# Moving cutoff, index-conversion and window-flag work from the vector to the scalar engine, doubling the scalar-issued row fetches, and adding one gather buffer to the edge pipeline

A Trainium2 kernel in raw Bass, reviewed for correctness before it was run.

## The reference

~~~python
import numpy as np
import jax
import jax.numpy as jnp
def _softmax(x, axis=-1):
    return jax.nn.softmax(x, axis=axis)
def _gelu(x):
    return jax.nn.gelu(x, approximate=True)
def _silu(x):
    return jax.nn.silu(x)
def _sigmoid(x):
    return jax.nn.sigmoid(x)
def _layernorm(x, axis=-1, eps=1e-05):
    m = jnp.mean(x, axis=axis, keepdims=True)
    v = jnp.var(x, axis=axis, keepdims=True)
    return (x - m) / jnp.sqrt(v + eps)
def _scatter_add(tgt, idx, src, axis=0):
    return tgt.at[idx].add(src)
def _segment_sum(src, seg, n):
    return jax.ops.segment_sum(src, seg, n)
kernel_name = 'mk_gnn_preln_d1_gnn_r8_529638'
def setup_inputs(seed: int=0):
    np.random.seed(seed)
    _w = jnp.asarray
    def _rec_inputs():
        import jax
        import jax.numpy as jnp
        _gk = jax.random.key(seed)
        x = -0.0003713 + 1 * jax.random.normal(jax.random.fold_in(_gk, 1), (12500, 128), jnp.float32)
        _s = jax.random.randint(jax.random.fold_in(_gk, 2), (100000,), 0, 12500, jnp.int32)
        _d = jax.random.randint(jax.random.fold_in(_gk, 3), (100000,), 0, 12500, jnp.int32)
        _loop = jnp.arange(12500, dtype=jnp.int32)
        src = jnp.concatenate([_s, _d, _loop])
        dst = jnp.concatenate([_d, _s, _loop])
        _o = jnp.argsort(dst, stable=True)
        src = src[_o]
        dst = dst[_o]
        edge_attr_50 = 0.000152336 + 1.00009 * jax.random.normal(jax.random.fold_in(_gk, 11), (212500, 50), jnp.float32)
        edge_weight = jax.random.uniform(jax.random.fold_in(_gk, 13), (212500,), jnp.float32, 0.0, 0.999998)
        return (x, src, dst, edge_attr_50, edge_weight)
    x, src, dst, edge_attr_50, edge_weight = _rec_inputs()
    def _L0_gnn_setup():
        import jax, jax.numpy as jnp
        import numpy as np
        PI = float(np.pi)
        SHIFT = float(np.log(2.0))
        CUTOFF = 10.0
        N_NODES = 12500
        N_EDGES = 80000
        HIDDEN = 128
        NFILT = 128
        NGAUSS = 50
        def ssp(x):
            return jax.nn.softplus(x) - SHIFT
        key = jax.random.key(seed)
        ks = jax.random.split(key, 12)
        x = jax.random.normal(ks[0], (N_NODES, HIDDEN), dtype=jnp.float32)
        edge_index = jax.random.randint(ks[1], (2, N_EDGES), 0, N_NODES, dtype=jnp.int64)
        edge_weight = jax.random.uniform(ks[2], (N_EDGES,), dtype=jnp.float32)
        edge_attr = jax.random.normal(ks[3], (N_EDGES, NGAUSS), dtype=jnp.float32)
        def xav(k, shape):
            fan_in, fan_out = (shape[0], shape[1])
            lim = np.sqrt(6.0 / (fan_in + fan_out))
            return jax.random.uniform(k, shape, dtype=jnp.float32, minval=-lim, maxval=lim)
        mlp_w1 = xav(ks[4], (NGAUSS, NFILT))
        mlp_b1 = jnp.zeros((NFILT,), dtype=jnp.float32)
        mlp_w2 = xav(ks[5], (NFILT, NFILT))
        mlp_b2 = jnp.zeros((NFILT,), dtype=jnp.float32)
        lin1_w = xav(ks[6], (HIDDEN, NFILT))
        lin2_w = xav(ks[7], (NFILT, HIDDEN))
        lin2_b = jnp.zeros((HIDDEN,), dtype=jnp.float32)
        lin_w = xav(ks[8], (HIDDEN, HIDDEN))
        lin_b = jnp.zeros((HIDDEN,), dtype=jnp.float32)
        return {'x': x, 'edge_index': edge_index, 'edge_weight': edge_weight, 'edge_attr': edge_attr, 'mlp_w1': mlp_w1, 'mlp_b1': mlp_b1, 'mlp_w2': mlp_w2, 'mlp_b2': mlp_b2, 'lin1_w': lin1_w, 'lin2_w': lin2_w, 'lin2_b': lin2_b, 'lin_w': lin_w, 'lin_b': lin_b}
    _L0_gnn_all = _L0_gnn_setup()
    _L0_gnn_in = {k: v for k, v in _L0_gnn_all.items() if k in ('mlp_w1', 'mlp_b1', 'mlp_w2', 'mlp_b2', 'lin1_w', 'lin2_w', 'lin2_b', 'lin_w', 'lin_b')}
    del _L0_gnn_all
    return {'x': x, 'src': src, 'dst': dst, 'edge_attr_50': edge_attr_50, 'edge_weight': edge_weight, 'L0_gnn_mlp_w1': _L0_gnn_in['mlp_w1'], 'L0_gnn_mlp_b1': _L0_gnn_in['mlp_b1'], 'L0_gnn_mlp_w2': _L0_gnn_in['mlp_w2'], 'L0_gnn_mlp_b2': _L0_gnn_in['mlp_b2'], 'L0_gnn_lin1_w': _L0_gnn_in['lin1_w'], 'L0_gnn_lin2_w': _L0_gnn_in['lin2_w'], 'L0_gnn_lin2_b': _L0_gnn_in['lin2_b'], 'L0_gnn_lin_w': _L0_gnn_in['lin_w'], 'L0_gnn_lin_b': _L0_gnn_in['lin_b']}
def reference(x, src, dst, edge_attr_50, edge_weight, L0_gnn_mlp_w1, L0_gnn_mlp_b1, L0_gnn_mlp_w2, L0_gnn_mlp_b2, L0_gnn_lin1_w, L0_gnn_lin2_w, L0_gnn_lin2_b, L0_gnn_lin_w, L0_gnn_lin_b):
    import jax
    import jax.numpy as jnp
    def _L0_gnn_ref(x, edge_index, edge_weight, edge_attr, mlp_w1, mlp_b1, mlp_w2, mlp_b2, lin1_w, lin2_w, lin2_b, lin_w, lin_b):
        import jax, jax.numpy as jnp
        import numpy as np
        PI = float(np.pi)
        SHIFT = float(np.log(2.0))
        CUTOFF = 10.0
        N_NODES = 12500
        N_EDGES = 80000
        HIDDEN = 128
        NFILT = 128
        NGAUSS = 50
        def ssp(x):
            return jax.nn.softplus(x) - SHIFT
        C = 0.5 * (jnp.cos(edge_weight * PI / CUTOFF) + 1.0)
        h = ssp(edge_attr @ mlp_w1 + mlp_b1)
        W = (h @ mlp_w2 + mlp_b2) * C[:, None]
        xp = x @ lin1_w
        src, dst = (edge_index[0], edge_index[1])
        msg = xp[src] * W
        agg = jax.ops.segment_sum(msg, dst, num_segments=x.shape[0])
        out = agg @ lin2_w + lin2_b
        out = ssp(out)
        out = out @ lin_w + lin_b
        return out
    edge_index = jnp.stack([src, dst])
    h = jnp.maximum(_layernorm(x, axis=-1), 0.0)
    x = x + _L0_gnn_ref(h, edge_index, edge_weight, edge_attr_50, L0_gnn_mlp_w1, L0_gnn_mlp_b1, L0_gnn_mlp_w2, L0_gnn_mlp_b2, L0_gnn_lin1_w, L0_gnn_lin2_w, L0_gnn_lin2_b, L0_gnn_lin_w, L0_gnn_lin_b)
    return x
_drawn_inputs = setup_inputs
def setup_inputs(seed=0):
    import zlib
    import numpy as np
    out = dict(_drawn_inputs(seed))
    spreads = {'L0_gnn_mlp_b1': (0.0, 0.1),
     'L0_gnn_mlp_b2': (0.0, 0.1),
     'L0_gnn_lin2_b': (0.0, 0.1),
     'L0_gnn_lin_b': (0.0, 0.1)}
    factors = {'edge_weight': 8.0}
    for name, (base, spread) in spreads.items():
        noise = np.random.default_rng([zlib.crc32(name.encode()), seed]).standard_normal(out[name].shape)
        drawn = base * np.exp(spread * noise) if base else spread * noise
        out[name] = jnp.asarray(drawn.astype(out[name].dtype))
    for name, factor in factors.items():
        out[name] = (out[name] * factor).astype(out[name].dtype)
    return out
~~~

## The kernel before

This version passed the check below.

Parts that the change does not touch are left out, as marked.

~~~python
import numpy as np
import concourse.bass as bass
from concourse import mybir
from contextlib import ExitStack
NODES = 12500
EDGES = 212500
D = 128
NG = 50
TILE = 128
NT = -(-EDGES // TILE)
QT = 4
QE = QT * TILE
NQ = -(-NT // QT)
WIN = 64
WIDE = 512
NWIDE = -(-NODES // WIDE)
CHQ = 4
ODD = 64
NCH = -(-NQ // CHQ)
LN2 = float(np.log(2.0))
CLAMP = 40.0
EPS = 1e-5
MAGIC = 12582912.0
NNC = -(-NODES // 512)
FULL = (NODES // 512) * 512
PER = FULL // TILE
NR = 16
NPC = NNC + NR
NPT = NPC * QT
# ... lines 30 to 33 left out
STEPS = NQ + 10
FLAG_STEP = 18
Y_POOL = 3
NFL = -(-NT // 512)
AT_STEP = {starts(c): c for c in range(NNC)}
SHORT = NNC - 2
def at_step(first, short):
    return {starts(c) + (short if c == SHORT else first): c for c in range(NNC)}
CLAMP_STEP, LOG_STEP, PLUS_STEP = at_step(1, 0), at_step(1, 1), at_step(2, 1)
LAST_STEP, ADD_STEP = at_step(3, 1), at_step(4, 2)
def quad(q):
    t0 = q * QT
    n = min(QT, NT - t0)
    last = min(TILE, EDGES - (t0 + n - 1) * TILE)
    return t0, n, last
ROWS = 32
NH = (NCH - 3 - 2) * ROWS // TILE
HQ = {18 + (j + 1) * TILE * CHQ // ROWS: j for j in range(NH) if 18 + (j + 1) * TILE * CHQ // ROWS < NQ - 2}
HQ[NQ - 1] = len(HQ)
HAND = sorted(HQ)
NH = len(HAND)
END = (NH - 1) * TILE + quad(NQ - 1)[2]
PAIR_ROWS = 8
FIRST = 8
NA = (NQ - 12 - FIRST) // 2 * PAIR_ROWS // TILE
AQ = {FIRST + (j + 1) * TILE * 2 // PAIR_ROWS + 4: j for j in range(NA)}
A_HAND = sorted(AQ)
def gnn_kernel(nc, x, src_t, dst_t, dbase, ew_t, attr_t, w1, b1, w2, b2, lin1, lin2, lin2b, lin, linb, eye, win, due,
               one, zero, src_h, src_a, out):
    f32, bf16, i32 = mybir.dt.float32, mybir.dt.bfloat16, mybir.dt.int32
    ALU = mybir.AluOpType
    ACT = mybir.ActivationFunctionType
    XG_N, TB_N, X1_N, OH_N = 26, 4, 4, 2
    ST_N, XR_N = 6, 4
    AT_N = 3
    HT_N = 3
    HA_N = 2
    xp = nc.dram_tensor("xp_scratch", (NODES, D), f32, kind="Internal").ap()
    ctx = ExitStack()
    with ctx:
        def sb(name, shape, dt=f32):
            return ctx.enter_context(nc.sbuf_tensor(name, shape, dt))
        def ps(name):
            return ctx.enter_context(nc.psum_tensor(name, [128, 512], f32))
        def sem(name):
            return ctx.enter_context(nc.semaphore(name))
        AG = sb("AG", [128, NWIDE * WIDE])
        XR = [sb(f"XR{i}", [128, 512]) for i in range(XR_N)]
        IX = sb("IX", [128, NT], i32)
        DI = sb("DI", [128, NT], i32)
        REL = sb("REL", [128, NT])
        CC = sb("CC", [128, NT])
        CK = sb("CK", [128, NT])
        BI = sb("BI", [128, NQ], i32)
        BF = sb("BF", [128, NQ])
        FM = sb("FM", [1, 2])
        TF = sb("TF", [128, 512])
        DUE = TF[0:1, 0:NQ]
# ... lines 92 to 96 left out
        EYE = sb("EYE", [D, D])
        WI = sb("WI", [128, WIDE])
        B3 = sb("B3", [128, 2])
        ones = sb("ones", [128, 128], bf16)
        SCR = sb("SCR", [128, max(-(-NT // 2), NPT * 6)])
        ST = SCR[:, 0:NPT * 6].rearrange("p (t s) -> p t s", s=6)
        VB = SCR[:, 0:-(-NT // 2)].bitcast(bf16)[:, 0:NT]
        FT = sb("FT", [1, NT], i32)
        FL = sb("FL", [1, 1], i32)
# ... lines 106 to 108 left out
        BPB = sb("BPB", [128, 2, 512], bf16)
        BP = [BPB[:, i, :] for i in range(2)]
        BR = sb("BR", [128, 2, 2, D])
        AT = [sb(f"AT{i}", [ODD + NG + 1, CHQ // 2 * QE]) for i in range(AT_N)]
        TB = [sb(f"TB{i}", [128, 512]) for i in range(TB_N)]
        XG = [sb(f"XG{i}", [128, 512]) for i in range(XG_N)]
        OH = [sb(f"OH{i}", [128, 2 * QT, WIN]) for i in range(OH_N)]
        HALF = sb("HALF", [128, 1])
        SI = sb("SI", [NH, TILE], i32)
        SA = sb("SA", [NA, TILE], i32)
        HT = [sb(f"HT{i}", [128, D]) for i in range(HT_N)]
        HA = [sb(f"HA{i}", [128, D]) for i in range(HA_N)]
        MV = sb("MV", [128, NPT, 2])
        RV = sb("RV", [128, NPT])
        RS = sb("RS", [128, NPT])
        RT = sb("RT", [128, NPT])
        PX = [ps(f"PX{i}") for i in range(X1_N)]
        PW = [ps(f"PW{i}") for i in range(2)]
        PA = ps("PA")
        PF = ps("PF")
        PN = PW + [PA, PX[3]]
        ZT = [sb(f"ZT{i}", [128, 512]) for i in range(3)]
        STG = [XG[NR + i] for i in range(ST_N)]
        s_wt = sem("s_wt")
        s_tb = sem("s_tb")
        s_bs = sem("s_bs")
        s_b3 = sem("s_b3")
        s_i0 = sem("s_i0")
        s_ix = sem("s_ix")
        s_dx = sem("s_dx")
        s_xn = [sem(f"s_xn{i}") for i in range(14)]
        s_v = sem("s_v")
        s_bp = sem("s_bp")
        s_cw = sem("s_cw")
        s_cst = sem("s_cst")
        s_sin = sem("s_sin")
        s_mv = sem("s_mv")
        s_sub = sem("s_sub")
        s_ms = sem("s_ms")
        s_nw = sem("s_nw")
        s_st = sem("s_st")
        s_mn = sem("s_mn")
# ... lines 151 to 156 left out
        s_xs = [sem(f"s_xs{i}") for i in range(ST_N)]
        s_at = [sem(f"s_at{i}") for i in range(AT_N)]
        s_x1 = sem("s_x1")
        s_ex = sem("s_ex")
# ... lines 161 to 163 left out
        s_oh = sem("s_oh")
        s_g = [sem(f"s_g{i}") for i in range(XG_N)]
        s_m = sem("s_m")
        s_ab = sem("s_ab")
# ... lines 168 to 194 left out
        WP = PA[:, 2 * WIN:3 * WIN]
# ... lines 196 to 217 left out
        XL = [0, 1] + list(range(2, NNC, 2)) + [NNC]
        BATCHES = [0, 2, 6, 10, 14, 18, 22, NNC] + list(range(NNC + 4, NPC, 4)) + [NPC]
# ... lines 220 to 231 left out
        def _(e):
            e.dma_start(IX[:, 0:NR * QT], src_t[:, 0:NR * QT]).then_inc(s_i0, 16)
            for j in range(len(XL) - 1):
                c0, c1 = XL[j], min(XL[j + 1], FULL // 512)
                if c0 < c1:
                    e.dma_start(AG[:, c0 * 512:c1 * 512].rearrange("p (t d) -> p t d", d=D),
                                X3[:, c0 * QT:c1 * QT, :]).then_inc(s_xn[j], 16)
                if XL[j + 1] == NNC:
                    for o, m in parts(NNC - 1):
# ... lines 241 to 244 left out
            def keep(c):
# ... lines 246 to 250 left out
                else:
                    for o, m in parts(c):
                        e.dma_start(xp[FULL + o:FULL + o + m, :], slot[0:m, o:o + D]).then_inc(done, 16)
            tables = [(CC[:, :], ew_t, s_tb), (IX[:, NR * QT:], src_t[:, NR * QT:], s_ix),
                      (B3[:, 0:1], lin2b.rearrange("(p a) -> p a", a=1), s_bs),
# ... lines 256 to 271 left out
            def load(k):
                if k >= AT_N:
                    e.wait_ge(s_x1, min(NQ, (k - AT_N + 1) * CHQ))
                for r in range(2):
                    A = AT[k % AT_N][ODD * r:ODD * r + NG, :]
                    if k < NCH - 1:
                        e.dma_start(A.rearrange("p (j e) -> p j e", e=QE),
                                    attr_t[:, k * CHQ * QE:(k + 1) * CHQ * QE].rearrange(
                                        "p (j r e) -> p r j e", r=2, e=QE)[:, r]).then_inc(s_at[k % AT_N], 16)
                    else:
                        for j in range(CHQ // 2):
                            e0 = (k * CHQ + 2 * j + r) * QE
                            w = min(QE, EDGES - e0)
                            e.dma_start(A[:, j * QE:j * QE + w], attr_t[:, e0:e0 + w]).then_inc(s_at[k % AT_N], 16)
            load(0)
            e.wait_ge(s_sub, NNC)
# ... lines 288 to 312 left out
            e.dma_start(SI[:, :], src_h).then_inc(s_si, 16)
            e.dma_start(SA[:, :], src_a).then_inc(s_sa, 16)
            e.wait_ge(s_si, 16)
            for i in range(ST_N):
                n = len(range(i, NNC, ST_N))
                e.wait_ge(s_xs[i], 16 * n + (16 if (NNC - 1) % ST_N == i else 0))
            def fetch(a, b):
                n = a
                while n < b:
# ... lines 322 to 328 left out
                    for i, v in enumerate(at):
                        e.dma_start(HT[j % HT_N][p + i:p + i + 1, :], xp[bass.ds(v, 1), :]).then_inc(s_r[j % HT_N], 16)
                    n += m
            c = r = 0
# ... lines 333 to 346 left out
            for i in range(XR_N):
                n = len(range(i, NNC, XR_N))
                e.wait_ge(s_out[i], 16 * n + (16 if (NNC - 1) % XR_N == i and NODES % TILE else 0))
        @block.gpsimd
        def _(e):
# ... lines 352 to 362 left out
            for q in range(NR, NQ):
                t0, n, last = quad(q)
                if q >= XG_N:
                    e.wait_ge(s_sc, q - XG_N + 1)
                for k in range(n):
                    if k == 0 and q in HQ or k == 1 and q in AQ:
                        continue
                    p = last if k == n - 1 else TILE
                    e.indirect_dma_start(XG[q % XG_N][0:p, k * D:(k + 1) * D], None, xp,
                                         bass.IndirectOffsetOnAxis(ap=IX[0:p, t0 + k:t0 + k + 1], axis=0)
                                         ).then_inc(s_g[q % XG_N], 16)
        @block.scalar
        def _(e):
            def rstd(b):
# ... lines 377 to 379 left out
                e.wait_ge(s_rl, b + 1)
                e.activation(RS[:, t0:t1], RV[:, t0:t1], ACT.Exp, scale=-0.5).then_inc(s_rs, 1)
            e.preload_act_table_set("natural_log_exp_and_others")
            def carry(c):
# ... lines 384 to 386 left out
                    e.wait_ge(s_xs[c % ST_N], 16 * (c // ST_N))
                to = STG[c % ST_N] if c < NNC else XG[c - NNC]
                for k, (o, m) in enumerate(parts(c)):
                    ins = e.activation(to[0:m, o:o + D], PN[c % 4][0:m, o:o + D], ACT.Copy,
                                       scale=RS[0:m, QT * c + k:QT * c + k + 1])
                ins.then_inc(s_xe, 1)
            def cutoff():
                e.wait_ge(s_b3, 1)
                for k in range(3):
                    row = slice(32 * k, 32 * k + 1)
                    e.activation(BP[0][row, :].rearrange("p (n d) -> p n d", d=D),
                                 B16[k][row, 0:1, :].to_broadcast([1, QT, D]), ACT.Copy).then_inc(s_bq, 1)
                    e.activation(BP[1][row, 0:D], B16[k][row, 1, :], ACT.Copy).then_inc(s_bq, 1)
                e.wait_ge(s_cst, 1)
                e.wait_ge(s_cw, 1)
                e.activation(CK[:, :], CK[:, :], ACT.Sin, scale=float(np.pi)).then_inc(s_sin, 1)
                e.wait_ge(s_sin, 1)
                e.activation(CK[:, :], CK[:, :], ACT.Square).then_inc(s_sin, 1)
                e.wait_ge(s_sin, 2)
                e.activation(CC[:, :], CK[:, :], ACT.Copy, scale=-1.0, bias=1.0).then_inc(s_sin, 1)
                e.preload_act_table_set("natural_log_exp_and_others")
            for c in range(NPC + 3):
                if c == NNC + 5:
                    cutoff()
                for b in range(len(BATCHES) - 1):
                    if c == BATCHES[b + 1] - 1:
                        rstd(b)
                if c < NPC:
                    w = parts(c)[-1][0] + parts(c)[-1][1]
                    e.wait_ge(s_ce, c + 1)
                    if c >= 3:
                        e.wait_ge(s_pp, c - 2)
                    e.activation(ZT[c % 3][:, 0:w], PX[c % 3][:, 0:w], ACT.Relu).then_inc(s_re, 1)
                if 0 <= c - 3 < NPC:
                    carry(c - 3)
            def fetch(n):
                j, p = n // TILE, n % TILE
                if j >= NA:
                    return
                if n == 0:
                    e.wait_ge(s_sa, 16)
                    for i in range(ST_N):
                        m = len(range(i, NNC, ST_N))
                        e.wait_ge(s_xs[i], 16 * m + (16 if (NNC - 1) % ST_N == i else 0))
                if p == 0 and j >= HA_N:
                    e.wait_ge(s_sc, A_HAND[j - HA_N] + 1)
                _, at = nc.values_load_multi_w_load_instructions(
                    SA[j:j + 1, p:p + PAIR_ROWS], engines=[mybir.EngineType.Activation], min_val=0, max_val=NODES - 1,
                    skip_runtime_bounds_check_because="src holds node numbers, which are below NODES")
                for i, v in enumerate(at):
                    e.dma_start(HA[j % HA_N][p + i:p + i + 1, :], xp[bass.ds(v, 1), :]).then_inc(s_ra[j % HA_N], 16)
            for i in range(STEPS):
                q = i
                if q < NQ:
                    t0, n, last = quad(q)
                    w = (n - 1) * TILE + last
                    T = TB[q % TB_N]
                    e.wait_ge(s_x1, q + 1)
                    if q >= TB_N:
                        e.wait_ge(s_w, q - TB_N + 1)
                    e.activation(T[:, 0:w], PX[q % X1_N][:, 0:w], ACT.Abs).then_inc(s_ab, 1)
                    e.wait_ge(s_ab, q + 1)
                    e.activation(T[:, 0:w], T[:, 0:w], ACT.Exp, scale=-1.0).then_inc(s_ex, 1)
                    e.wait_ge(s_ex, q + 1)
                    e.activation(T[:, 0:w], T[:, 0:w], ACT.Ln, scale=0.5, bias=HALF[:, :]).then_inc(s_ln, 1)
                if i >= FIRST and (i - FIRST) % 2 == 0:
                    fetch((i - FIRST) // 2 * PAIR_ROWS)
                if i in LOG_STEP:
                    c = LOG_STEP[i]
                    n0, w, _ = nodes(c)
                    e.wait_ge(s_fc, c + 1)
                    e.activation(TF[:, 0:w], TF[:, 0:w], ACT.Exp).then_inc(s_fx, 1)
                    e.wait_ge(s_fx, c + 1)
                    e.activation(TF[:, 0:w], TF[:, 0:w], ACT.Ln, scale=0.5, bias=HALF[:, :]).then_inc(s_fl, 1)
        @block.vector
        def _(e):
            chain = [0]
            def link(ins):
                chain[0] += 1
                ins.then_inc(s_v, 1)
                e.wait_ge(s_v, chain[0])
            e.memset(HALF[:, :], 0.5).then_inc(s_cst, 1)
            e.memset(ones[:, :], 1.0).then_inc(s_cst, 1)
            link(e.memset(BPB[:, :, :], 0.0))
            e.memset(MV[:, QT * NNC - QT:QT * NNC, :], 1.0).then_inc(s_ms, 1)
            def moments(c):
                if c < NNC and c in XL:
                    e.wait_ge(s_xn[XL.index(c)], 32 if XL[XL.index(c) + 1] == NNC else 16)
                if c >= NNC:
                    e.wait_ge(s_g[c - NNC], 16 * QT)
                for k, (o, m) in enumerate(parts(c)):
                    ins = e.bn_stats(ST[0:m, QT * c + k, :], source(c)[0:m, o:o + D])
                ins.then_inc(s_st, 1)
            def means(c):
                e.wait_ge(s_st, c + 1)
                if c == NNC - 1:
                    e.wait_ge(s_ms, 1)
                for k, (o, m) in enumerate(parts(c)):
                    ins = e.bn_aggr(MV[0:m, QT * c + k, :], ST[0:m, QT * c + k, :])
                ins.then_inc(s_mn, 1)
                if c + 1 in BATCHES:
                    _, _, t0, t1 = batch(BATCHES.index(c + 1) - 1)
                    e.wait_ge(s_mn, c + 1)
                    link(e.tensor_scalar_add(RT[:, t0:t1], MV[:, t0:t1, 1], EPS))
                    e.tensor_copy(RV[:, t0:t1], RT[:, t0:t1]).then_inc(s_mv, 1)
            def center(c):
# ... lines 493 to 499 left out
            def newton(b):
                _, _, t0, t1 = batch(b)
                e.wait_ge(s_rs, b + 1)
                link(e.tensor_tensor(RV[:, t0:t1], RS[:, t0:t1], RS[:, t0:t1], ALU.mult))
                link(e.tensor_tensor(RV[:, t0:t1], RV[:, t0:t1], RT[:, t0:t1], ALU.mult))
                link(e.tensor_scalar(RV[:, t0:t1], RV[:, t0:t1], -0.5, 1.5, ALU.mult, ALU.add))
                e.tensor_tensor(RS[:, t0:t1], RS[:, t0:t1], RV[:, t0:t1], ALU.mult).then_inc(s_nw, 1)
            def norms(a, b):
                for c in range(a, b):
# ... lines 509 to 512 left out
                        moments(c + 1)
                    center(c)
                    if c + 1 in BATCHES:
                        newton(BATCHES.index(c + 1) - 1)
            norms(0, NNC)
            e.wait_ge(s_tb, 16)
            link(e.tensor_scalar(CK[:, :], CC[:, :], 0.05, MAGIC, ALU.mult, ALU.add))
            link(e.tensor_scalar_add(CK[:, :], CK[:, :], -MAGIC))
            e.scalar_tensor_tensor(out=CK[:, :], in0=CC[:, :], scalar=0.05, in1=CK[:, :],
                                   op0=ALU.mult, op1=ALU.subtract).then_inc(s_cw, 1)
            e.wait_ge(s_bs, 48)
            for k in range(3):
                src, rest = BR[:, k % 2, :, :], BR[:, 1 - k % 2, :, :]
                link(e.tensor_copy(B16[k], src))
                if k < 2:
                    link(e.tensor_tensor(rest, src, B16[k], ALU.subtract))
            e.sem_inc(s_b3)
            e.tensor_scalar_add(B3[:, 1:2], B3[:, 0:1], -LN2).then_inc(s_bp, 1)
            e.wait_ge(s_bp, 1)
            norms(NNC, NPC)
            e.wait_ge(s_sin, 3)
            e.wait_ge(s_dx, 16 * (11 + 2 * AT_N))
            e.tensor_copy(BF[:, :], BI[:, :])
            link(e.tensor_copy(REL[:, :], DI[:, :]))
            nf = NT // QT
            rel = REL[:, 0:nf * QT].rearrange("p (q t) -> p q t", t=QT)
            link(e.tensor_tensor(rel, rel, BF[:, 0:nf].unsqueeze(2).to_broadcast([128, nf, QT]), ALU.subtract))
            if NT % QT:
                link(e.tensor_scalar(REL[:, nf * QT:NT], REL[:, nf * QT:NT], BF[:, nf:nf + 1], None, ALU.subtract))
            e.wait_ge(s_bq, 6)
            e.wait_ge(s_az, 16)
            e.wait_ge(s_xe, NPC)
            link(e.tensor_copy(WP, WI[:, 0:WIN]))
            def plus_x(c):
                n0, w, _ = nodes(c)
                full = w // TILE
                e.wait_ge(s_f2, c + 1)
                e.wait_ge(s_xr[c % XR_N], 16 * (c // XR_N + 1) + (16 if w % TILE else 0))
                V = XR[c % XR_N][:, 0:full * D]
                ins = e.tensor_tensor(V, PF[:, 0:full * D], V, ALU.add)
                if w % TILE:
                    m = w % TILE
                    V = XR[c % XR_N][0:m, full * D:full * D + D]
                    ins = e.tensor_tensor(V, PF[0:m, full * D:full * D + D], V, ALU.add)
                ins.then_inc(s_fo, 1)
            tail = EDGES - (NT - 1) * TILE
            for i in range(STEPS):
                q = i - 1
                if 0 <= q < NQ:
                    t0, n, last = quad(q)
                    w = (n - 1) * TILE + last
                    e.wait_ge(s_ln, q + 1)
                    T = TB[q % TB_N]
                    e.scalar_tensor_tensor(out=T[:, 0:w], in0=PX[q % X1_N][:, 0:w], scalar=0.0,
                                           in1=T[:, 0:w], op0=ALU.max, op1=ALU.add).then_inc(s_h, 1)
                pair = [q for q in (i - 6, i - 5) if i % 2 == 0 and 0 <= q < NQ - 2]
                pair += [i - 5] if NQ - 2 <= i - 5 < NQ else []
                at = [e.value_load(BI[0:1, q:q + 1], min_val=0, max_val=NODES - 1) for q in pair]
                for q, base in zip(pair, at):
                    e.wait_ge(s_sc, q + 1 if q >= NQ - 2 else q + 2 - q % 2)
                    if q:
                        e.wait_ge(s_ac, q)
                    A = AG[:, bass.ds(base, WIN)]
                    e.tensor_tensor(A, A, sums(q), ALU.add).then_inc(s_ac, 1)
                q = i - 2
                if q % 2 == 0 and 0 <= q < NQ:
                    for o, t0, n, p in onehots(q):
                        ins = e.tensor_tensor(OH[q // 2 % OH_N][0:p, o:o + n, :],
                                              WP[0:p, :].unsqueeze(1).to_broadcast([p, n, WIN]),
                                              REL[0:p, t0:t0 + n].unsqueeze(2).to_broadcast([p, n, WIN]), ALU.is_equal)
                    ins.then_inc(s_oh, 1)
                if i in ADD_STEP and ADD_STEP[i] == SHORT:
                    plus_x(SHORT)
                q = i - 3
                if 0 <= q < NQ:
                    t0, n, last = quad(q)
                    p = last if n == 1 else TILE
                    e.wait_ge(s_w, q + 1)
                    e.wait_ge(s_g[q % XG_N], filled(q))
                    if q in HQ:
                        e.wait_ge(s_r[HQ[q] % HT_N], 16 * (TILE * (HQ[q] // HT_N) + (last if q == NQ - 1 else TILE)))
                    if q in AQ:
                        e.wait_ge(s_ra[AQ[q] % HA_N], 16 * TILE * (AQ[q] // HA_N + 1))
                    for k in range(n):
                        G = rows(q, k)[0:p, :]
                        ins = e.scalar_tensor_tensor(out=G, in0=PW[q % 2][0:p, k * D:(k + 1) * D],
                                                     scalar=CC[0:p, t0 + k:t0 + k + 1], in1=G,
                                                     op0=ALU.mult, op1=ALU.mult)
                    ins.then_inc(s_m, 1)
                if i == FLAG_STEP:
                    link(e.memset(CK[:, NT - 1:NT], 0.0))
                    for p, a, b in ((TILE, 0, NT - 1), (tail, NT - 1, NT)):
                        link(e.tensor_scalar(CK[0:p, a:b], REL[0:p, a:b], WIN - 0.5, None, ALU.is_gt))
                        link(e.scalar_tensor_tensor(out=CK[0:p, a:b], in0=REL[0:p, a:b], scalar=-0.5, in1=CK[0:p, a:b],
                                                    op0=ALU.is_lt, op1=ALU.add))
                    link(e.tensor_copy(VB[:, :], CK[:, :]))
                    e.tensor_tensor(CK[:, :], CK[:, :], CC[:, :], ALU.mult).then_inc(s_vb, 1)
                if 0 <= i - FLAG_STEP - 2 < NFL:
                    j = i - FLAG_STEP - 2
                    a, b = j * 512, min(NT, j * 512 + 512)
                    e.wait_ge(s_fp, j + 1)
                    link(e.tensor_copy(FT[:, a:b], PF[0:1, 0:b - a]))
                    e.sem_inc(s_ft)
                    if j == NFL - 1:
                        link(e.tensor_reduce(FM[:, 0:1], FT[:, :], mybir.AxisListType.X, ALU.max))
                        link(e.tensor_tensor(DUE, BF[0:1, :], DUE, ALU.is_lt))
                        link(e.tensor_reduce(FM[:, 1:2], DUE, mybir.AxisListType.X, ALU.max))
                        link(e.tensor_tensor(FL[:, :], FM[:, 0:1], FM[:, 1:2], ALU.max))
                if i in ADD_STEP and ADD_STEP[i] != SHORT:
                    plus_x(ADD_STEP[i])
                if i in PLUS_STEP:
                    c = PLUS_STEP[i]
                    n0, w, _ = nodes(c)
                    e.wait_ge(s_fl, c + 1)
                    e.scalar_tensor_tensor(out=TF[:, 0:w], in0=PF[:, 0:w], scalar=B3[:, 1:2], in1=TF[:, 0:w],
                                           op0=ALU.add, op1=ALU.max).then_inc(s_fh, 1)
                if i in CLAMP_STEP:
                    c = CLAMP_STEP[i]
                    n0, w, _ = nodes(c)
                    e.wait_ge(s_f1, c + 1)
                    if c:
                        e.wait_ge(s_f2, c)
                    e.tensor_scalar(TF[:, 0:w], PF[:, 0:w], B3[:, 0:1], CLAMP, ALU.add, ALU.min).then_inc(s_fc, 1)
        @block.tensor
        def _(e):
            def turn(c):
                e.wait_ge(s_sub, c + 1)
                if c >= 3:
                    e.wait_ge(s_re, c - 2)
                for k, (o, m) in enumerate(parts(c)):
                    ins = e.transpose(PX[c % 3][:, o:o + m], TB[c % 4][0:m, k * D:(k + 1) * D], EYE[0:m, 0:m])
                ins.then_inc(s_ce, 1)
            e.wait_ge(s_wt, 32)
            turn(0)
            for c in range(NPC):
# ... lines 648 to 650 left out
                if c >= 4:
                    e.wait_ge(s_xe, c - 3)
                for k, (o, m) in enumerate(parts(c)):
                    ins = e.matmul(PN[c % 4][0:m, k * D:(k + 1) * D], ZT[c % 3][:, o:o + m], L1[:, :],
                                   start=True, stop=True)
                ins.then_inc(s_pp, 1)
            e.wait_ge(s_dx, 16 * (11 + 2 * AT_N))
            e.wait_ge(s_bp, 1)
            e.wait_ge(s_bq, 6)
            e.wait_ge(s_cst, 2)
            for i in range(STEPS):
                q = i
                if q < NQ and q % 2 == 0:
                    k = q // CHQ
                    e.wait_ge(s_at[k % AT_N], 32 * (k // AT_N + 1) + (32 if k == NCH - 1 else 0))
                    if q < X1_N:
                        e.wait_ge(s_re, NPC)
                        e.wait_ge(s_xe, NPC)
                    else:
                        e.wait_ge(s_h, q - X1_N + 2)
                    o = (q % CHQ) // 2 * QE
                    _, n, last = quad(q + 1)
                    w = [QE, (n - 1) * TILE + last]
                    turns = [(0, 0), (0, 1), (1, 0), (1, 1)] if w[1] == QE else [(0, 0), (1, 0), (0, 1), (1, 1)]
                    for half, r in turns:
                        a = half * QE // 2
                        b = min(a + QE // 2, w[r])
                        if a < b:
                            K = slice(ODD * r, ODD * r + NG + 1)
                            ins = e.matmul(PX[(q + r) % X1_N][:, a:b], W1[K, :], AT[k % AT_N][K, o + a:o + b],
                                           start=(a == 0), stop=(b == w[r]))
                            if b == w[r]:
                                ins.then_inc(s_x1, 1)
                q = i - 2
                if 0 <= q < NQ:
# ... lines 686 to 690 left out
                    P = PW[q % 2]
# ... lines 692 to 698 left out
                    ins.then_inc(s_w, 1)
                pair = [q for q in (i - 5, i - 4) if i % 2 and 0 <= q < NQ - 2]
                pair += [i - 4] if NQ - 2 <= i - 4 < NQ else []
                for q in pair:
                    t0, n, last = quad(q)
                    e.wait_ge(s_m, q + 1)
                    e.wait_ge(s_oh, q // 2 + 1)
                    if q >= 2 and q % 2 == 0 and q < NQ - 2:
                        e.wait_ge(s_ac, q)
                    for k in range(n):
                        p = last if k == n - 1 else TILE
                        for f in (0, D // 2):
                            ins = e.matmul(sums(q)[f:f + D // 2, :],
                                           rows(q, k)[0:p, f:f + D // 2],
                                           OH[q // 2 % OH_N][0:p, q % 2 * QT + k, :], start=(k == 0), stop=(k == n - 1))
                    ins.then_inc(s_sc, 1)
                if 0 <= i - FLAG_STEP - 1 < NFL:
                    j = i - FLAG_STEP - 1
                    a, b = j * 512, min(NT, j * 512 + 512)
                    if j == 0:
                        e.wait_ge(s_vb, 1)
                    else:
                        e.wait_ge(s_ft, j)
                    e.matmul(PF[0:1, 0:b - a], ones[:, 0:1], VB[:, a:b], start=True, stop=True).then_inc(s_fp, 1)
                if i in LAST_STEP:
                    c = LAST_STEP[i]
                    n0, w, tiles = nodes(c)
                    e.wait_ge(s_fh, c + 1)
                    for j, (o, m) in enumerate(tiles):
                        e.matmul(PF[0:m, j * D:(j + 1) * D], ones[:, 0:m], BP[1][:, 0:D], start=True, stop=False)
                        ins = e.matmul(PF[0:m, j * D:(j + 1) * D], TF[:, o:o + m], L3[:, :],
                                       start=False, stop=True)
                    ins.then_inc(s_f2, 1)
                if i in AT_STEP:
                    c = AT_STEP[i]
                    n0, w, _ = nodes(c)
                    e.wait_ge(s_ac, done_by(c) + 1)
                    e.wait_ge(s_fo, c)
                    e.matmul(PF[:, 0:w], L2[:, :], AG[:, n0:n0 + w], start=True, stop=True).then_inc(s_f1, 1)
        first.close()
        tail = EDGES - (NT - 1) * TILE
        flagged = nc.values_load(FL[0:1, 0:1], min_val=0, max_val=TILE)
        with nc.If(flagged > 0):
            nc.vector.tensor_copy(REL[:, :], DI[:, :])
            nc.all_engine_barrier()
            def fix(t, p):
                i = nc.sync.dma_start(AT[0][0:NG, 0:p], attr_t[:, bass.ds(t * TILE, p)])
                i.then_inc(s_za, 16)
                nc.sync.wait_ge(s_za, 16)
                nc.sync.sem_clear(s_za)
                nc.vector.tensor_copy(IX1[:, :], IX[:, bass.ds(t, 1)])
                nc.vector.tensor_copy(D1[:, 0:1], REL[:, bass.ds(t, 1)])
                nc.vector.tensor_copy(C1[:, :], CK[:, bass.ds(t, 1)])
                nc.all_engine_barrier()
                g = nc.gpsimd.indirect_dma_start(XG[0][0:p, 0:D], None, xp,
                                                 bass.IndirectOffsetOnAxis(ap=IX1[0:p, 0:1], axis=0))
                g.then_inc(s_zg, 16)
                nc.gpsimd.wait_ge(s_zg, 16)
                nc.gpsimd.dma_reset(range(s_zg.num, s_zg.num + 1))
                nc.gpsimd.sem_clear(s_zg)
                nc.tensor.matmul(PX[0][:, 0:p], W1[0:NG + 1, :], AT[0][0:NG + 1, 0:p], start=True, stop=True)
                nc.all_engine_barrier()
                T = TB[0][:, 0:p]
                nc.scalar.activation(T, PX[0][:, 0:p], ACT.Abs)
                nc.all_engine_barrier()
                nc.scalar.activation(T, T, ACT.Exp, scale=-1.0)
                nc.all_engine_barrier()
                nc.scalar.activation(T, T, ACT.Ln, scale=0.5, bias=HALF[:, :])
                nc.all_engine_barrier()
                nc.vector.scalar_tensor_tensor(out=T, in0=PX[0][:, 0:p], scalar=0.0, in1=T,
                                               op0=ALU.max, op1=ALU.add)
                nc.all_engine_barrier()
                nc.tensor.matmul(PW[0][0:p, 0:D], ones[:, 0:p], BP[0][:, 0:D], start=True, stop=False)
                nc.tensor.matmul(PW[0][0:p, 0:D], T, W2[:, :], start=False, stop=True)
                nc.all_engine_barrier()
                nc.vector.tensor_tensor(XG[0][0:p, 0:D], PW[0][0:p, 0:D], XG[0][0:p, 0:D], ALU.mult)
                nc.all_engine_barrier()
                with nc.Fori(0, NWIDE) as j:
                    nc.vector.tensor_scalar(TB[1][0:p, :], WI[0:p, :], D1[0:p, 0:1], C1[0:p, 0:1],
                                            ALU.is_equal, ALU.mult)
                    nc.all_engine_barrier()
                    nc.tensor.matmul(PA[:, :], XG[0][0:p, 0:D], TB[1][0:p, :], start=True, stop=True)
                    nc.vector.tensor_scalar_add(D1[:, 1:2], D1[:, 0:1], -float(WIDE))
                    nc.all_engine_barrier()
                    A = AG[:, bass.ds(j * WIDE, WIDE)]
                    nc.vector.tensor_tensor(A, A, PA[:, :], ALU.add)
                    nc.vector.tensor_copy(D1[:, 0:1], D1[:, 1:2])
                    nc.all_engine_barrier()
            with nc.Fori(0, NT - 1) as t:
                found = nc.values_load(FT[0:1, bass.ds(t, 1)], min_val=0, max_val=TILE)
                with nc.If(found > 0):
                    fix(t, TILE)
            found = nc.values_load(FT[0:1, NT - 1:NT], min_val=0, max_val=TILE)
            with nc.If(found > 0):
                fix(NT - 1, tail)
            nc.all_engine_barrier()
            def close(n0, w):
                full = w // TILE
                m = w % TILE
                R = TB[1]
                nc.sync.dma_start(R[:, 0:full * D].rearrange("p (t d) -> p t d", d=D),
                                  x[bass.ds(n0, full * TILE), :].rearrange("(t p) d -> p t d", p=TILE)
                                  ).then_inc(s_za, 16)
                if m:
                    nc.sync.dma_start(R[0:m, full * D:full * D + D], x[bass.ds(n0 + full * TILE, m), :]
                                      ).then_inc(s_zb, 16)
                    nc.sync.wait_ge(s_zb, 16)
                nc.sync.wait_ge(s_za, 16)
                nc.sync.sem_clear(s_za)
                nc.tensor.matmul(PF[:, 0:w], L2[:, :], AG[:, bass.ds(n0, w)], start=True, stop=True)
                nc.all_engine_barrier()
                T = TF[:, 0:w]
                nc.vector.tensor_scalar(T, PF[:, 0:w], B3[:, 0:1], CLAMP, ALU.add, ALU.min)
                nc.all_engine_barrier()
                nc.scalar.activation(T, T, ACT.Exp)
# ... lines 814 to 841 left out
def kernel(**inputs):
# ... lines 843 to 851 left out
    arrays = {
# ... lines 853 to 873 left out
        "win": _np.tile(_np.arange(WIDE, dtype=_np.float32), (TILE, 1)),
    }
    nc = _bacc.Bacc("TRN2", target_bir_lowering=False, num_devices=1)
    args = {n: nc.dram_tensor(n, a.shape, _mybir.dt.from_np(a.dtype), kind="ExternalInput").ap()
            for n, a in arrays.items()}
    args["out"] = nc.dram_tensor("out", (NODES, D), _mybir.dt.float32, kind="ExternalOutput").ap()
# ... lines 880 to 883 left out
~~~

## The change

The change takes load off the vector engine. The range reduction of the cutoff, the integer-to-float conversion of the node tables and the out-of-window flag become scalar-engine activations, with the quad bases put in an idle PSUM bank for the one large subtraction. The scalar engine also fetches eight rows of `xp` every step instead of every second step, spread between its activations, so the gather engine has fewer tiles to fetch. One more `XG` buffer and a looser wait for the first edge matmuls let the main loop start earlier. The exact flag mask is now built only inside the rare repair branch.

~~~diff
--- before.py
+++ after.py
@@ -52,19 +52,19 @@
 HQ[NQ - 1] = len(HQ)
 HAND = sorted(HQ)
 NH = len(HAND)
 END = (NH - 1) * TILE + quad(NQ - 1)[2]
-PAIR_ROWS = 8
+TURN_ROWS = 8
 FIRST = 8
-NA = (NQ - 12 - FIRST) // 2 * PAIR_ROWS // TILE
-AQ = {FIRST + (j + 1) * TILE * 2 // PAIR_ROWS + 4: j for j in range(NA)}
+NA = (NQ - 12 - FIRST) * TURN_ROWS // TILE
+AQ = {FIRST + (j + 1) * TILE // TURN_ROWS + 4: j for j in range(NA)}
 A_HAND = sorted(AQ)
 def gnn_kernel(nc, x, src_t, dst_t, dbase, ew_t, attr_t, w1, b1, w2, b2, lin1, lin2, lin2b, lin, linb, eye, win, due,
                one, zero, src_h, src_a, out):
     f32, bf16, i32 = mybir.dt.float32, mybir.dt.bfloat16, mybir.dt.int32
     ALU = mybir.AluOpType
     ACT = mybir.ActivationFunctionType
-    XG_N, TB_N, X1_N, OH_N = 26, 4, 4, 2
+    XG_N, TB_N, X1_N, OH_N = 27, 4, 4, 2
     ST_N, XR_N = 6, 4
     AT_N = 3
     HT_N = 3
     HA_N = 2
@@ -113,8 +113,9 @@
         TB = [sb(f"TB{i}", [128, 512]) for i in range(TB_N)]
         XG = [sb(f"XG{i}", [128, 512]) for i in range(XG_N)]
         OH = [sb(f"OH{i}", [128, 2 * QT, WIN]) for i in range(OH_N)]
         HALF = sb("HALF", [128, 1])
+        MID = sb("MID", [128, 2])
         SI = sb("SI", [NH, TILE], i32)
         SA = sb("SA", [NA, TILE], i32)
         HT = [sb(f"HT{i}", [128, D]) for i in range(HT_N)]
         HA = [sb(f"HA{i}", [128, D]) for i in range(HA_N)]
@@ -126,8 +127,9 @@
         PW = [ps(f"PW{i}") for i in range(2)]
         PA = ps("PA")
         PF = ps("PF")
         PN = PW + [PA, PX[3]]
+        BQ = PF[:, 0:NQ]
         ZT = [sb(f"ZT{i}", [128, 512]) for i in range(3)]
         STG = [XG[NR + i] for i in range(ST_N)]
         s_wt = sem("s_wt")
         s_tb = sem("s_tb")
@@ -140,8 +142,12 @@
         s_v = sem("s_v")
         s_bp = sem("s_bp")
         s_cw = sem("s_cw")
         s_cst = sem("s_cst")
+        s_ck = sem("s_ck")
+        s_di = sem("s_di")
+        s_rel = sem("s_rel")
+        s_far = sem("s_far")
         s_sin = sem("s_sin")
         s_mv = sem("s_mv")
         s_sub = sem("s_sub")
         s_ms = sem("s_ms")
@@ -389,26 +395,46 @@
                 for k, (o, m) in enumerate(parts(c)):
                     ins = e.activation(to[0:m, o:o + D], PN[c % 4][0:m, o:o + D], ACT.Copy,
                                        scale=RS[0:m, QT * c + k:QT * c + k + 1])
                 ins.then_inc(s_xe, 1)
+            def turns():
+                e.wait_ge(s_tb, 16)
+                e.activation(CK[:, :], CC[:, :], ACT.Copy, scale=0.05, bias=MAGIC).then_inc(s_ck, 1)
+                e.wait_ge(s_ck, 1)
+                e.activation(CK[:, :], CK[:, :], ACT.Copy, bias=-MAGIC).then_inc(s_ck, 1)
+            def places():
+                e.wait_ge(s_dx, 16 * (11 + 2 * AT_N))
+                e.activation(BF[:, :], BI[:, :], ACT.Copy).then_inc(s_di, 1)
+                e.activation(BQ, BI[:, :], ACT.Copy).then_inc(s_di, 1)
+                e.activation(REL[:, :], DI[:, :], ACT.Copy).then_inc(s_di, 1)
+            def far():
+                e.wait_ge(s_rel, 2)
+                for p, a, b in ((TILE, 0, NT - 1), (EDGES - (NT - 1) * TILE, NT - 1, NT)):
+                    e.activation(CK[0:p, a:b], REL[0:p, a:b], ACT.Abs, bias=MID[0:p, 0:1]).then_inc(s_far, 1)
+                e.wait_ge(s_far, 2)
+                for p, a, b in ((TILE, 0, NT - 1), (EDGES - (NT - 1) * TILE, NT - 1, NT)):
+                    e.activation(VB[0:p, a:b], CK[0:p, a:b], ACT.Relu, scale=2.0, bias=MID[0:p, 1:2]).then_inc(s_vb, 1)
             def cutoff():
                 e.wait_ge(s_b3, 1)
                 for k in range(3):
                     row = slice(32 * k, 32 * k + 1)
                     e.activation(BP[0][row, :].rearrange("p (n d) -> p n d", d=D),
                                  B16[k][row, 0:1, :].to_broadcast([1, QT, D]), ACT.Copy).then_inc(s_bq, 1)
                     e.activation(BP[1][row, 0:D], B16[k][row, 1, :], ACT.Copy).then_inc(s_bq, 1)
-                e.wait_ge(s_cst, 1)
-                e.wait_ge(s_cw, 1)
+                e.wait_ge(s_cw, 4)
                 e.activation(CK[:, :], CK[:, :], ACT.Sin, scale=float(np.pi)).then_inc(s_sin, 1)
                 e.wait_ge(s_sin, 1)
                 e.activation(CK[:, :], CK[:, :], ACT.Square).then_inc(s_sin, 1)
                 e.wait_ge(s_sin, 2)
                 e.activation(CC[:, :], CK[:, :], ACT.Copy, scale=-1.0, bias=1.0).then_inc(s_sin, 1)
                 e.preload_act_table_set("natural_log_exp_and_others")
             for c in range(NPC + 3):
+                if c == NNC - 3:
+                    turns()
                 if c == NNC + 5:
                     cutoff()
+                if c == NNC + 7:
+                    places()
                 for b in range(len(BATCHES) - 1):
                     if c == BATCHES[b + 1] - 1:
                         rstd(b)
                 if c < NPC:
@@ -418,9 +444,10 @@
                         e.wait_ge(s_pp, c - 2)
                     e.activation(ZT[c % 3][:, 0:w], PX[c % 3][:, 0:w], ACT.Relu).then_inc(s_re, 1)
                 if 0 <= c - 3 < NPC:
                     carry(c - 3)
-            def fetch(n):
+            held = []
+            def numbers(n):
                 j, p = n // TILE, n % TILE
                 if j >= NA:
                     return
                 if n == 0:
@@ -430,12 +457,16 @@
                         e.wait_ge(s_xs[i], 16 * m + (16 if (NNC - 1) % ST_N == i else 0))
                 if p == 0 and j >= HA_N:
                     e.wait_ge(s_sc, A_HAND[j - HA_N] + 1)
                 _, at = nc.values_load_multi_w_load_instructions(
-                    SA[j:j + 1, p:p + PAIR_ROWS], engines=[mybir.EngineType.Activation], min_val=0, max_val=NODES - 1,
+                    SA[j:j + 1, p:p + TURN_ROWS], engines=[mybir.EngineType.Activation], min_val=0, max_val=NODES - 1,
                     skip_runtime_bounds_check_because="src holds node numbers, which are below NODES")
-                for i, v in enumerate(at):
-                    e.dma_start(HA[j % HA_N][p + i:p + i + 1, :], xp[bass.ds(v, 1), :]).then_inc(s_ra[j % HA_N], 16)
+                held.extend((j, p + i, v) for i, v in enumerate(at))
+            def fetch(m):
+                for j, p, v in held[:m]:
+                    e.dma_start(HA[j % HA_N][p:p + 1, :], xp[bass.ds(v, 1), :]).then_inc(s_ra[j % HA_N], 16)
+                del held[:m]
+            e.wait_ge(s_cst, 4)
             for i in range(STEPS):
                 q = i
                 if q < NQ:
                     t0, n, last = quad(q)
@@ -444,14 +475,19 @@
                     e.wait_ge(s_x1, q + 1)
                     if q >= TB_N:
                         e.wait_ge(s_w, q - TB_N + 1)
                     e.activation(T[:, 0:w], PX[q % X1_N][:, 0:w], ACT.Abs).then_inc(s_ab, 1)
+                    fetch(2)
                     e.wait_ge(s_ab, q + 1)
                     e.activation(T[:, 0:w], T[:, 0:w], ACT.Exp, scale=-1.0).then_inc(s_ex, 1)
+                    fetch(2)
                     e.wait_ge(s_ex, q + 1)
                     e.activation(T[:, 0:w], T[:, 0:w], ACT.Ln, scale=0.5, bias=HALF[:, :]).then_inc(s_ln, 1)
-                if i >= FIRST and (i - FIRST) % 2 == 0:
-                    fetch((i - FIRST) // 2 * PAIR_ROWS)
+                if i == FLAG_STEP:
+                    far()
+                if i >= FIRST:
+                    numbers((i - FIRST) * TURN_ROWS)
+                    fetch(4)
                 if i in LOG_STEP:
                     c = LOG_STEP[i]
                     n0, w, _ = nodes(c)
                     e.wait_ge(s_fc, c + 1)
@@ -466,8 +502,10 @@
                 ins.then_inc(s_v, 1)
                 e.wait_ge(s_v, chain[0])
             e.memset(HALF[:, :], 0.5).then_inc(s_cst, 1)
             e.memset(ones[:, :], 1.0).then_inc(s_cst, 1)
+            e.memset(MID[:, 0:1], 0.5 - WIN / 2).then_inc(s_cst, 1)
+            e.memset(MID[:, 1:2], 1.0 - WIN).then_inc(s_cst, 1)
             link(e.memset(BPB[:, :, :], 0.0))
             e.memset(MV[:, QT * NNC - QT:QT * NNC, :], 1.0).then_inc(s_ms, 1)
             def moments(c):
                 if c < NNC and c in XL:
@@ -515,12 +553,13 @@
                     if c + 1 in BATCHES:
                         newton(BATCHES.index(c + 1) - 1)
             norms(0, NNC)
             e.wait_ge(s_tb, 16)
-            link(e.tensor_scalar(CK[:, :], CC[:, :], 0.05, MAGIC, ALU.mult, ALU.add))
-            link(e.tensor_scalar_add(CK[:, :], CK[:, :], -MAGIC))
-            e.scalar_tensor_tensor(out=CK[:, :], in0=CC[:, :], scalar=0.05, in1=CK[:, :],
-                                   op0=ALU.mult, op1=ALU.subtract).then_inc(s_cw, 1)
+            e.wait_ge(s_ck, 2)
+            for a in range(0, NT, -(-NT // 4)):
+                b = min(NT, a - (-NT // 4))
+                e.scalar_tensor_tensor(out=CK[:, a:b], in0=CC[:, a:b], scalar=0.05, in1=CK[:, a:b],
+                                       op0=ALU.mult, op1=ALU.subtract).then_inc(s_cw, 1)
             e.wait_ge(s_bs, 48)
             for k in range(3):
                 src, rest = BR[:, k % 2, :, :], BR[:, 1 - k % 2, :, :]
                 link(e.tensor_copy(B16[k], src))
@@ -531,15 +570,16 @@
             e.wait_ge(s_bp, 1)
             norms(NNC, NPC)
             e.wait_ge(s_sin, 3)
             e.wait_ge(s_dx, 16 * (11 + 2 * AT_N))
-            e.tensor_copy(BF[:, :], BI[:, :])
-            link(e.tensor_copy(REL[:, :], DI[:, :]))
+            e.memset(VB[:, NT - 1:NT], 0.0).then_inc(s_rel, 1)
+            e.wait_ge(s_di, 3)
             nf = NT // QT
-            rel = REL[:, 0:nf * QT].rearrange("p (q t) -> p q t", t=QT)
-            link(e.tensor_tensor(rel, rel, BF[:, 0:nf].unsqueeze(2).to_broadcast([128, nf, QT]), ALU.subtract))
             if NT % QT:
                 link(e.tensor_scalar(REL[:, nf * QT:NT], REL[:, nf * QT:NT], BF[:, nf:nf + 1], None, ALU.subtract))
+            rel = REL[:, 0:nf * QT].rearrange("p (q t) -> p q t", t=QT)
+            e.tensor_tensor(rel, rel, BQ[:, 0:nf].unsqueeze(2).to_broadcast([128, nf, QT]), ALU.subtract).then_inc(s_rel, 1)
+            e.wait_ge(s_rel, 2)
             e.wait_ge(s_bq, 6)
             e.wait_ge(s_az, 16)
             e.wait_ge(s_xe, NPC)
             link(e.tensor_copy(WP, WI[:, 0:WIN]))
@@ -554,9 +594,8 @@
                     m = w % TILE
                     V = XR[c % XR_N][0:m, full * D:full * D + D]
                     ins = e.tensor_tensor(V, PF[0:m, full * D:full * D + D], V, ALU.add)
                 ins.then_inc(s_fo, 1)
-            tail = EDGES - (NT - 1) * TILE
             for i in range(STEPS):
                 q = i - 1
                 if 0 <= q < NQ:
                     t0, n, last = quad(q)
@@ -598,16 +637,8 @@
                         ins = e.scalar_tensor_tensor(out=G, in0=PW[q % 2][0:p, k * D:(k + 1) * D],
                                                      scalar=CC[0:p, t0 + k:t0 + k + 1], in1=G,
                                                      op0=ALU.mult, op1=ALU.mult)
                     ins.then_inc(s_m, 1)
-                if i == FLAG_STEP:
-                    link(e.memset(CK[:, NT - 1:NT], 0.0))
-                    for p, a, b in ((TILE, 0, NT - 1), (tail, NT - 1, NT)):
-                        link(e.tensor_scalar(CK[0:p, a:b], REL[0:p, a:b], WIN - 0.5, None, ALU.is_gt))
-                        link(e.scalar_tensor_tensor(out=CK[0:p, a:b], in0=REL[0:p, a:b], scalar=-0.5, in1=CK[0:p, a:b],
-                                                    op0=ALU.is_lt, op1=ALU.add))
-                    link(e.tensor_copy(VB[:, :], CK[:, :]))
-                    e.tensor_tensor(CK[:, :], CK[:, :], CC[:, :], ALU.mult).then_inc(s_vb, 1)
                 if 0 <= i - FLAG_STEP - 2 < NFL:
                     j = i - FLAG_STEP - 2
                     a, b = j * 512, min(NT, j * 512 + 512)
                     e.wait_ge(s_fp, j + 1)
@@ -656,16 +687,17 @@
                 ins.then_inc(s_pp, 1)
             e.wait_ge(s_dx, 16 * (11 + 2 * AT_N))
             e.wait_ge(s_bp, 1)
             e.wait_ge(s_bq, 6)
-            e.wait_ge(s_cst, 2)
+            e.wait_ge(s_cst, 4)
             for i in range(STEPS):
                 q = i
                 if q < NQ and q % 2 == 0:
                     k = q // CHQ
                     e.wait_ge(s_at[k % AT_N], 32 * (k // AT_N + 1) + (32 if k == NCH - 1 else 0))
-                    if q < X1_N:
+                    if q == 0:
                         e.wait_ge(s_re, NPC)
+                    elif q < X1_N:
                         e.wait_ge(s_xe, NPC)
                     else:
                         e.wait_ge(s_h, q - X1_N + 2)
                     o = (q % CHQ) // 2 * QE
@@ -715,9 +747,9 @@
                 if 0 <= i - FLAG_STEP - 1 < NFL:
                     j = i - FLAG_STEP - 1
                     a, b = j * 512, min(NT, j * 512 + 512)
                     if j == 0:
-                        e.wait_ge(s_vb, 1)
+                        e.wait_ge(s_vb, 2)
                     else:
                         e.wait_ge(s_ft, j)
                     e.matmul(PF[0:1, 0:b - a], ones[:, 0:1], VB[:, a:b], start=True, stop=True).then_inc(s_fp, 1)
                 if i in LAST_STEP:
@@ -736,10 +768,20 @@
                     e.wait_ge(s_fo, c)
                     e.matmul(PF[:, 0:w], L2[:, :], AG[:, n0:n0 + w], start=True, stop=True).then_inc(s_f1, 1)
         first.close()
         tail = EDGES - (NT - 1) * TILE
-        flagged = nc.values_load(FL[0:1, 0:1], min_val=0, max_val=TILE)
+        flagged = nc.values_load(FL[0:1, 0:1], min_val=0, max_val=2 * TILE * NODES)
         with nc.If(flagged > 0):
+            nc.vector.memset(CK[:, NT - 1:NT], 0.0)
+            nc.all_engine_barrier()
+            for p, a, b in ((TILE, 0, NT - 1), (tail, NT - 1, NT)):
+                nc.vector.tensor_scalar(CK[0:p, a:b], REL[0:p, a:b], WIN - 0.5, None, ALU.is_gt)
+                nc.all_engine_barrier()
+                nc.vector.scalar_tensor_tensor(out=CK[0:p, a:b], in0=REL[0:p, a:b], scalar=-0.5, in1=CK[0:p, a:b],
+                                               op0=ALU.is_lt, op1=ALU.add)
+                nc.all_engine_barrier()
+            nc.vector.tensor_tensor(CK[:, :], CK[:, :], CC[:, :], ALU.mult)
+            nc.all_engine_barrier()
             nc.vector.tensor_copy(REL[:, :], DI[:, :])
             nc.all_engine_barrier()
             def fix(t, p):
                 i = nc.sync.dma_start(AT[0][0:NG, 0:p], attr_t[:, bass.ds(t * TILE, p)])
@@ -784,12 +826,12 @@
                     nc.vector.tensor_tensor(A, A, PA[:, :], ALU.add)
                     nc.vector.tensor_copy(D1[:, 0:1], D1[:, 1:2])
                     nc.all_engine_barrier()
             with nc.Fori(0, NT - 1) as t:
-                found = nc.values_load(FT[0:1, bass.ds(t, 1)], min_val=0, max_val=TILE)
+                found = nc.values_load(FT[0:1, bass.ds(t, 1)], min_val=0, max_val=2 * TILE * NODES)
                 with nc.If(found > 0):
                     fix(t, TILE)
-            found = nc.values_load(FT[0:1, NT - 1:NT], min_val=0, max_val=TILE)
+            found = nc.values_load(FT[0:1, NT - 1:NT], min_val=0, max_val=2 * TILE * NODES)
             with nc.If(found > 0):
                 fix(NT - 1, tail)
             nc.all_engine_barrier()
             def close(n0, w):
~~~

## The check

The check is the build for the chip, then a run in the instruction-level simulator with its race detector on. The run must end, and the outputs must be finite and agree with the reference within bounds. The ways it can end:

A. it passes
B. a data race: two accesses to the same memory (SBUF, PSUM or DRAM) that nothing orders, a PSUM bank conflict among them
C. a semaphore race: a wait that different increments can meet, or an increment or clear that is not ordered with a wait and can change what the wait sees
D. deadlock or hang: instructions wait on each other for ever, whether the build finds the cycle, the simulator stops, or the run times out
E. NaN or inf turns up in an output or on the way
F. wrong values: finite, but they differ from the reference by more than the check allows
G. a read of memory that was never written or still holds another tile's data, or an access out of bounds
H. the build refuses the kernel: no space, an operand or instruction that the hardware rules do not allow, or a check of the builder such as low-precision accumulation
I. the chip stops the program with an error

## The review, before the run

Sizes: NT=1661, NQ=416, NNC=25, NPC=41, last tile 20 rows.

**CK and CC.**
- `turns()` waits `s_tb` 16. Its second Copy waits `s_ck` 1, and vector waits `s_ck` 2.
- The vector split has starts 0, 416, 832 and 1248, so there are four increments. They match `e.wait_ge(s_cw, 4)`, which precedes Sin and the overwrite of CC.
- `far()` rewrites CK only after `s_rel` 2. Vector reaches that after `s_sin` 3, so the earlier CK reads are finished.
- Weights stay below 8, so 0.05·w is below 0.4 and the magic rounding gives 0. The fp32 multiply-add does the rounding.

**BF, BQ, REL.**
- `places()` waits the full `s_dx` count (272), and vector waits `s_di` 3 of 3.
- BQ is 416 columns of PF, and the visible norm phase uses only PW, PA and PX.
- The subtraction has one SBUF and one PSUM input, within the limit of one PSUM tensor input that the Trainium skill's PSUM page states.
- The next PF writer shown is the flag matmul at step 19, behind `s_vb` 2, which is behind `s_rel` 2. The node matmuls wait on `s_ac`, which vector raises later still.

**VB.**
- It aliases ST, but the last batch waits `s_mn` 41 before the memset.
- The memset covers column 1660 on all partitions. ACT then writes columns 0 to 1659 and rows 0 to 19 of the last column, so nothing is left unwritten.
- Two Relus raise `s_vb` to 2, and PE waits for 2.

**Flag numerics.**
- REL in 0..63 gives |REL−31.5| ≤ 31.5, and relu(2·31.5−63)=0. REL of −1 or 64 gives 2.
- All these values are exact, and bf16 keeps a positive value positive.
- The bound 2·128·12500 covers the sum. The repair branch rebuilds the old mask with barriers.

**MID and HALF.** Four memsets raise `s_cst`, and ACT and PE both wait for 4 before their loops.

**Row fetch.**
- NA = 396·8//128 = 24, and AQ = 28, 44, …, 396, disjoint from HQ.
- Each step issues 4 rows after `numbers`, then 2+2 in the next step, so `held` is empty at every load and at most eight values are live.
- The last rows go out at step 392, before the `q < NQ` guard ends.
- Tile j is fully issued by step 24+16j, and vector needs it at step 31+16j.
- HA reuse at step 8+16j waits for quad 16j−4, whose sums PE makes at step 16j+1. ACT's `s_w` wait at that step already puts PE beyond it, so there is no cycle.
- `s_ra` tops out at 12·2048 = 24576. Waits for j and j+2 cannot mix, since j+2 waits on `s_sc` after j was consumed.

**PE start.** Quad pair 0 writes PX[0] and PX[1], which only the Relus read (`s_re` 41). PX[3] is first written at q=2, behind `s_xe` 41, and PW and PA are written after that wait.

**XG_N=27.** NR+ST_N=22 still fits. The gather wait and `s_g` are indexed with XG_N.

**Space.** The SBUF tensors sum to about 211,000 bytes per partition. The SBUF page gives about 208 KiB (212,992) usable, so it fits by under 2 KiB. The unseen `B16` is assumed to be a view.

**Least trust: ACT waiting earlier on sync's table loads.** At c=22 ACT waits `s_tb`, before `carry(19)`. If sync issued the CC load after `keep(19)`, the two would block each other.

The old code already required that load before `keep(22)`: ACT's c=25 step needs vector's norm 25, which follows vector's own `s_tb` wait. CC also heads `tables`, so only a three-chunk interval would be fatal.

At c=32 every `keep` below 25 is already possible, so the `s_dx` wait should be safe.

Chances: A 78%, B 6%, C 2%, D 5%, E 1%, F 2%, G 1%, H 4%, I 1%.

Forecast: A

## The result

The version passed the check. It also gave the right result on a Trainium2 chip.

## Which parts matter

Each of these was run through the same check:

- the change without its part at lines 666 to 791 (from `if q < X1_N:`) of the kernel before: passed the check

## Why

No run shown isolates most of these places. The explanation is a reading of the code that agrees with the pass.

**CK.** In `turns()` ACT writes it twice, the second Copy behind `e.wait_ge(s_ck, 1)`. Vector waits `e.wait_ge(s_ck, 2)` and subtracts in four slices (starts 0, 416, 832, 1248), each raising `s_cw`. ACT's Sin waits `e.wait_ge(s_cw, 4)`. A wait left at 1 would let Sin overwrite three slices that vector might still be working on. In `far()` ACT reuses CK behind `s_rel` 2, which vector raises only after its own `s_sin` 3.

**BQ in PF.** ACT fills 416 columns of PF. Vector reads them after `e.wait_ge(s_di, 3)`, and three increments exist, so all three conversions must be done. The next PF writer shown is PE's flag matmul at step 19. It waits on `s_vb`, raised after `s_rel` 2, hence after vector's read.

**VB.** The memset of column 1660 covers the rows that the 20-row tail does not write. Without it the flag sum would take in leftover bits of `ST`, which shares the memory. The flag numbers are exact: REL 63 gives 2·31.5 − 63 = 0, and REL 64 gives 2.

**Row fetches.** `numbers` loads eight rows per step. `fetch(4)` issues four at once, and the two `fetch(2)` calls of the next step issue the rest, so `held` is empty at each load. Had only six been issued per step, the backlog would have grown by two every step. Vector waits for the whole tile, `16 * TILE * (AQ[q] // HA_N + 1)`. The next tile on the same semaphore is held back by `e.wait_ge(s_sc, A_HAND[j - HA_N] + 1)`, so its increments cannot fill an earlier wait. At step 8+16j ACT waits there for quad 16j−4. PE, the holder, makes those sums at its step 16j+1. ACT's earlier `s_w` wait in that step already needs PE's step 16j+6, so no cycle closes.

**Early PE start.** The pair at q=0 writes PX[0] and PX[1], which in the norm phase shown only the Relus read; `s_re` 41 covers them. PX[3] serves the norm phase as PN[3]. The edge loop first writes it at q=2, behind `s_xe` 41.

**The run with a part left out.** It drops the split start waits, the `s_vb` 2 wait, the wider load bounds and the mask rebuild, and it passes.
- The looser start is therefore not needed for a right result. Its effect on time is not shown.
- With `s_vb` at 1, the last Relu seems still ordered. Vector at step 20 waits for ACT's step-19 Ln, which follows `far()` in ACT's code. Vector then raises `s_ft`, on which PE's later flag matmuls wait.
- Without the rebuild, CK would hold the distances |REL − 31.5|, and `fix` would use them as weights for every edge of a flagged tile. A pass is a strong sign that `fix` ran for no tile on these inputs.

**Not settled.** No run shown tests a use of the rebuilt mask or of a tile flag above 0. Whether the outer branch was taken, which `DUE` can also cause, is not shown. A non-zero turn in the rounding was not run, since 0.05·w stays below 0.4. Sync's place for the `s_tb` load lies in lines left out. The pass shows no deadlock there but not how much slack remains.

## On a chip

The chip run gave the right result, so the main path is confirmed on silicon for that run. Both that run and the simulator pass leave open `fix` and the rebuilt mask it uses; by the run with a part left out, `fix` appears not to have been reached with these inputs. This rests on the code and the results shown.

## The review in hindsight

The forecast was right. The deciding steps were the counts: four `s_cw` slices against a wait of 4, three `s_di` increments against 3, and the chain from `s_rel` through `s_vb` to PE's first flag matmul in PF. The fetch arithmetic (4 rows, then 2+2, against 8 loaded) and the comparison of PE's step 16j+1 with ACT's `s_w` wait closed one possible deadlock.

The doubt about ACT waiting for `s_tb` before `carry(19)` was well placed. It was bounded from visible code, and the remainder sat in lines left out.

One real gap remains. "The repair branch rebuilds the old mask with barriers" counts as a check of the text only. The review did not ask whether these inputs ever reach that branch, so it did not separate what the check could exercise from what it could not.

## What to carry to other kernels

When work moves between engines, recount every semaphore whose increments were split or merged, and follow each reused buffer or PSUM bank to its next writer. When issue work is spread over steps, check that what is issued per step equals what is loaded, and that each semaphore wait covers a whole tile before the next tile may use that semaphore. A pass says nothing about the values from a branch the inputs do not enter: here the check passed even with the mask rebuild removed.
